# Gated Mamba scan over a context, then a top-two expert MLP

A Trainium2 kernel in raw Bass, and a series of changes to it. Each change is traced through the code, then its result is given.

Each compute engine walks five bodies of 32 slots (-1, 0, a `Fori` over 1 and 2, 3 and 4); body `b` projects batch `b + 1`, scans batch `b` and runs the expert layer of batch `b - 1`. A batch is four windows of 128 channels, and a window is eight groups of two states, which pass through the four slots of `ring`: the vector engine forms and scans them, the scalar engine makes the decays, and the pool multiplies by C. Three pairs of groups are summed through `pair_sum`, and the `y` matmuls add that sum to the last two groups. All matmul outputs share three banks of `wk`, taken in turn in the order of `JOBS`. The semaphores `filled` and `drained` order each bank, and `paired`, `pair_added`, `weighted`, `scanned` and `gated` order the scan.

## The inputs

The reference program's inputs, by name, type and shape:

~~~text
x: float32 [4, 512, 512]
ctx_1024: float32 [4, 512, 256]
g_xattn: float32 [1]
g_ffn: float32 [1]
L0_xattn_in_proj_w: float32 [512, 256]
L0_xattn_conv_w: float32 [512, 4]
L0_xattn_conv_b: float32 [512]
L0_xattn_x_proj_w: float32 [48, 512]
L0_xattn_dt_proj_w: float32 [512, 16]
L0_xattn_dt_proj_b: float32 [512]
L0_xattn_A_log: float32 [512, 16]
L0_xattn_D: float32 [512]
L0_ffn_gate_w: float32 [8, 512]
L0_ffn_wd: float32 [8, 128, 512]
L0_ffn_bd: float32 [8, 128]
L0_ffn_wu: float32 [8, 512, 128]
L0_ffn_bu: float32 [8, 512]
L0_ffn_ws_d: float32 [128, 512]
L0_ffn_bs_d: float32 [128]
L0_ffn_ws_u: float32 [512, 128]
L0_ffn_bs_u: float32 [512]
~~~

## The kernel

This version passes the check below.

~~~python
from contextlib import ExitStack
import concourse.bass as bass
from concourse import mybir
ALU = mybir.AluOpType
ACT = mybir.ActivationFunctionType
F32 = mybir.dt.float32
BF16 = mybir.dt.bfloat16
U32 = mybir.dt.uint32
P = 128
NB = 4
L = 512
DM = 512
DCTX = 256
KC = DCTX // P
NW = DM // P
NS = 16
PAIR = 2
NG = NS // PAIR
GB = NW * NG
R = 16
TAPS = 4
NX = 8
NE = NX + 1
NT = L // P
RING = 4
LAG = 2
LOW = 64
EPS = 1e-5
DMA = 16
PARTS = 3
NC = PARTS * NX
POOL_CONSTS = 8 + PARTS + NX
PICK_STEPS = 7
ROUTE_STEPS = 20
JOBS = {
    "y": [0, 8, 16, 24],
    "dt": [3, 11, 19, 27],
    "in_proj": [1, 9, 17, 21],
    "x_proj": [25],
    "mean": [3],
    "var": [5],
    "down": [5, 7, 8, 10, 11, 12, 13, 14, 15],
    "scale": [8],
    "logits": [9],
    "comb": [12],
    "mix": [13, 14, 15, 16, 16, 17, 18, 18],
    "up": [20, 22, 24, 28],
}
READS = {
    "y": [2, 10, 18, 26],
    "dt": [4.5, 12.5, 20.5, 28.5],
    "in_proj": [2.5, 10.5, 18.5, 22.5],
    "x_proj": [26.5],
    "mean": [4.5],
    "var": [6.5],
    "down": [7.5, 8.5, 9.5, 12.5, 13.5, 14.5, 15.5, 16.5, 17.5],
    "scale": [9.5],
    "logits": [10.5],
    "comb": [13.5],
    "mix": [14.5, 15.5, 16.5, 17.5, 17.5, 18.5, 19.5, 19.5],
    "up": [22.5, 24.5, 26.5, 30.5],
}
STEPS = {
    "start_up": [18, 21, 23, 26],
    "skip": [1.5, 9.5, 17.5, 25.5],
    "conv": [3.5, 11.5, 19.5, 22.5],
    "fix": [5.5, 13.5, 21.5, 29.5],
    "shares": [11.5],
    "add": [5, 7, 13, 15, 21, 23, 29, 31],
    "share_exp": [11.5],
    "square": [5.5],
    "silu_z": [4.5, 12.5, 20.5, 28.5],
    "silu_u": [4.5, 12.5, 20.5, 23.5],
    "gelu": [13.5, 16.5, 18.5],
}
UP_SPLIT = 4
GELUS = [(0, UP_SPLIT), (UP_SPLIT, 7), (7, NE)]
PAIRS = NG // 2 - 1
def windows_before(b, c):
    return is_int(b, 0) and c > 0 or b_ffn(b) and (b_scan(b) or c == 0)
def takes_part(b, name, k):
    if name == "y":
        return windows_before(b, k)
    if name in ("dt", "fix"):
        return (b_scan(b) or k == NW - 1) and not is_int(b, NB) and not (is_int(b, NB - 1) and k == NW - 1)
    if name in ("skip", "silu_z", "add"):
        return b_scan(b)
    if name in ("in_proj", "x_proj", "conv", "silu_u"):
        return b_prep(b)
    return b_ffn(b)
def due(b, time, *tables):
    return [(name, k) for table in tables for name in table for k, t in enumerate(table[name])
            if t == time and takes_part(b, name, k)]
def is_int(b, value):
    return isinstance(b, int) and b == value
def b_prep(b):
    return not (isinstance(b, int) and b >= NB - 1)
def b_ffn(b):
    return not (isinstance(b, int) and b <= 0)
def b_scan(b):
    return not (isinstance(b, int) and (b < 0 or b == NB))
def jobs_of_body(b):
    return [job for slot in range(GB) for job in due(b, slot, JOBS)]
BEFORE_FIRST = len(jobs_of_body(-1))
BEFORE_FULL = BEFORE_FIRST + len(jobs_of_body(0))
PER_FULL = len(jobs_of_body(1))
WORK_BANKS = 3
assert PER_FULL % WORK_BANKS == 0, PER_FULL
ORDER = {b: jobs_of_body(b) for b in range(-1, NB + 1)}
BEFORE = {-1: 0, 0: BEFORE_FIRST, NB: BEFORE_FULL + (NB - 2) * PER_FULL + len(ORDER[NB - 1])}
BEFORE.update({b: BEFORE_FULL + (b - 1) * PER_FULL for b in range(1, NB)})
def work(b, name, k=0):
    if isinstance(b, int):
        j = BEFORE[b] + ORDER[b].index((name, k))
        return j % WORK_BANKS, j // WORK_BANKS + 1
    j = BEFORE_FULL - PER_FULL + ORDER[1].index((name, k))
    return j % WORK_BANKS, b * (PER_FULL // WORK_BANKS) + (j // WORK_BANKS + 1)
def mamba_moe_kernel(nc, x, xT, ctxT, g_xattn, g_ffn, in_wT, conv_w, conv_b, xp_wT, dt_wT, dt_b, A_log, D,
                     gate_wT, wdT, bdT, wuT, bu, ws_dT, bs_d, ws_uT, bs_u, out):
    bc_dram = nc.dram_tensor("bc_scratch", (NB, 2 * NS, L), F32, kind="Internal").ap()
    x2_dram = nc.dram_tensor("x2_scratch", (NB, DM, L), F32, kind="Internal").ap()
    with ExitStack() as ctx:
        def sb(name, shape, dt=F32):
            return ctx.enter_context(nc.sbuf_tensor(name, shape, dt))
        def sem(name):
            return ctx.enter_context(nc.semaphore(name))
        decay = ctx.enter_context(nc.psum_tensor("decay", [P, 2, PAIR, L], F32))
        du = ctx.enter_context(nc.psum_tensor("du", [P, L], F32))
        wk = ctx.enter_context(nc.psum_tensor("wk", [P, WORK_BANKS, L], F32))
        in_w = sb("in_w", [P, KC, DM])
        xp_w = sb("xp_w", [P, NW, R + 2 * NS])
        rows_w = sb("rows_w", [LOW + NC + 1, DM])
        dt_w, b_up = rows_w[0:R, :], rows_w[LOW:LOW + NC + 1, :]
        gate_w = sb("gate_w", [P, NW, NX])
        w_down = sb("w_down", [P, NW, NE, P])
        w_up = sb("w_up", [P, NE, DM])
        conv_taps = sb("conv_taps", [P, NW, TAPS])
        conv_bias = sb("conv_bias", [P, NW])
        dt_bias = sb("dt_bias", [P, NW])
        d_skip = sb("d_skip", [P, NW])
        b_down = sb("b_down", [P, NE])
        a_neg = sb("a_neg", [P, NW, NS])
        gates = sb("gates", [P, 2])
        ident = sb("ident", [P, P])
        sel = sb("sel", [NC, NX], BF16)
        expert_no = sb("expert_no", [P, NX])
        consts = sb("consts", [P, 4])
        eps, minus_half, minus_one, one_of_dm = (consts[:, k:k + 1] for k in range(4))
        mean_w = one_of_dm.broadcast_to([P, P])
        ctx_in = sb("ctx_in", [P, KC, L])
        xpad = sb("xpad", [P, TAPS - 1 + L])
        sp_w = xpad[:, TAPS - 1:]
        u = sb("u", [P, NW + 1, L])
        rows_in = sb("rows_in", [LOW + NC + 1, L])
        x_dbl, combT = rows_in[0:R + 2 * NS, :], rows_in[LOW:LOW + NC + 1, :]
        comb_parts = sb("comb_parts", [NC, L], BF16)
        sp_e = sb("sp_e", [P, L])
        sp_l = sb("sp_l", [P, L])
        delta = sb("delta", [P, 2, L])
        bc = sb("bc", [P, NG, 2, PAIR, L])
        z = sb("z", [P, 2, L])
        z_stat = sb("z_stat", [P, 6])
        z_mv = sb("z_mv", [P, 2])
        z_ln = sb("z_ln", [P, 4])
        ring = sb("ring", [P, RING, PAIR, L])
        pair_sum = sb("pair_sum", [P, 2, PAIR, L])
        x_res = sb("x_res", [P, L])
        x2 = sb("x2", [P, NW, L])
        xc = sb("xc", [P, NW, L])
        rstd = sb("rstd", [P, L])
        h = sb("h", [P, NE, L])
        squares = h[:, NE - NW:NE, :]
        logit = sb("logit", [P, NT, NX])
        rstd_col = sb("rstd_col", [P, NT, 1])
        top = sb("top", [P, NT, NX])
        top_no = sb("top_no", [P, NT, NX], U32)
        top_f = sb("top_f", [P, NT, 2])
        share = sb("share", [P, 4, NT, 1])
        pick = sb("pick", [P, 3, NT, NX])
        part16 = sb("part16", [P, NT, NX], BF16)
        parts = sb("parts", [P, NT, PARTS, NX])
        x_out = sb("x_out", [P, 2, L])
        in_w_loaded = sem("in_w_loaded")
        ssm_loaded = sem("ssm_loaded")
        ffn_loaded = sem("ffn_loaded")
        pool_consts = sem("pool_consts")
        dve_consts = sem("dve_consts")
        act_consts = sem("act_consts")
        ctx_loaded = sem("ctx_loaded")
        z_loaded = [sem(f"z_loaded{k}") for k in range(2)]
        res_loaded = sem("res_loaded")
        u_copied = sem("u_copied")
        xdbl_stored = sem("xdbl_stored")
        b_loaded = [sem(f"b_loaded{k}") for k in range(NG)]
        c_loaded = [sem(f"c_loaded{k}") for k in range(NG)]
        x2_stored = sem("x2_stored")
        x2_loaded = [sem(f"x2_loaded{k}") for k in range(2)]
        out_stored = [sem(f"out_stored{k}") for k in range(2)]
        filled = [sem(f"filled{k}") for k in range(WORK_BANKS)]
        drained = [sem(f"drained{k}") for k in range(WORK_BANKS)]
        u_ready = sem("u_ready")
        softplus = sem("softplus")
        sp_fix = sem("sp_fix")
        sp_sum = sem("sp_sum")
        delta_ready = sem("delta_ready")
        du_ready = sem("du_ready")
        exp_ready = sem("exp_ready")
        outer_ready = sem("outer_ready")
        scanned = sem("scanned")
        weighted = sem("weighted")
        skipped = sem("skipped")
        paired = sem("paired")
        pair_added = sem("pair_added")
        conv_step = sem("conv_step")
        z_stats = sem("z_stats")
        z_scale = sem("z_scale")
        siluz_ready = sem("siluz_ready")
        gated = sem("gated")
        x2_ready = sem("x2_ready")
        squared = sem("squared")
        rstd_ready = sem("rstd_ready")
        route_step = sem("route_step")
        route_exp = sem("route_exp")
        gelu_done = sem("gelu_done")
        passed = sem("passed")
        block = ctx.enter_context(nc.Block())
        N_SSM = 8
        N_FFN = 9 + PARTS
        def wait(eng, s, value):
            if not isinstance(value, int) or value > 0:
                eng.wait_ge(s, value)
        def wait_filled(eng, b, name, k=0):
            bank, n = work(b, name, k)
            eng.wait_ge(filled[bank], n)
            return bank
        def wait_drained(eng, b, name, k=0):
            bank, n = work(b, name, k)
            eng.wait_ge(drained[bank], n)
        def apart(eng):
            eng.sem_inc(passed, 1)
        def u_place(c):
            return NW if c == NW - 1 else c
        def u_there(eng, b, c):
            if c == NW - 1:
                eng.wait_ge(u_copied, DMA * (b + 1))
            else:
                eng.wait_ge(u_ready, NW * b + c + 1)
        def each_batch(eng, body):
            body(-1)
            body(0)
            with eng.Fori(1, NB - 1) as b:
                body(b)
            body(NB - 1)
            body(NB)
        @block.sync
        def _(sp):
            def load_z(bb, c):
                wait(sp, gated, NW * bb + c - 1)
                apart(sp)
                sp.dma_start(z[:, c % 2, :], x[bb, c * P:(c + 1) * P, :]).then_inc(z_loaded[c % 2], DMA)
            def load_bc(m, g):
                wait(sp, outer_ready, GB * (m - 1) + GB - NG + g + 1)
                wait(sp, weighted, GB * (m - 1) + GB - NG + g + 1)
                apart(sp)
                for k, s in ((0, b_loaded[g]), (1, c_loaded[g])):
                    rows = bc_dram[m, k * NS + PAIR * g:k * NS + PAIR * g + PAIR, :].rearrange("n l -> (n l)")
                    sp.dma_start(bc[:, g, k].rearrange("p n l -> p (n l)"),
                                 rows.rearrange("(o f) -> o f", o=1).broadcast_to([P, PAIR * L])).then_inc(s, DMA)
            def reload_x2(m, d):
                wait(sp, x2_stored, DMA * (m + 1))
                wait(sp, out_stored[d % 2], DMA * (2 * m + d // 2 + 1))
                apart(sp)
                sp.dma_start(x_out[:, d % 2, :], x2_dram[m, d * P:(d + 1) * P, :]).then_inc(x2_loaded[d % 2], DMA)
            def store_out(b, m, d):
                wait_drained(sp, b, "up", d)
                apart(sp)
                sp.dma_start(out[m, d * P:(d + 1) * P, :], x_out[:, d % 2, :]).then_inc(out_stored[d % 2], DMA)
            for k in range(2):
                sp.sem_inc(out_stored[k], DMA)
            sp.dma_start(ctx_in[:], ctxT[0].rearrange("(k p) l -> p k l", p=P)).then_inc(ctx_loaded, DMA)
            sp.dma_start(in_w[:], in_wT.rearrange("(k p) e -> p k e", p=P)).then_inc(in_w_loaded, DMA)
            sp.dma_start(conv_taps[:], conv_w).then_inc(ssm_loaded, DMA)
            sp.dma_start(conv_bias[:], conv_b).then_inc(ssm_loaded, DMA)
            sp.dma_start(xp_w[:], xp_wT.rearrange("(c p) k -> p c k", p=P)).then_inc(ssm_loaded, DMA)
            sp.dma_start(dt_w, dt_wT).then_inc(ssm_loaded, DMA)
            sp.dma_start(dt_bias[:], dt_b).then_inc(ssm_loaded, DMA)
            sp.dma_start(a_neg[:], A_log).then_inc(ssm_loaded, DMA)
            sp.dma_start(d_skip[:], D).then_inc(ssm_loaded, DMA)
            sp.dma_start(gates[:, 0:1], g_xattn.rearrange("(o f) -> o f", o=1).broadcast_to([P, 1])).then_inc(ssm_loaded, DMA)
            load_z(0, 0)
            sp.dma_start(gates[:, 1:2], g_ffn.rearrange("(o f) -> o f", o=1).broadcast_to([P, 1])).then_inc(ffn_loaded, DMA)
            sp.dma_start(gate_w[:], gate_wT.rearrange("(k p) x -> p k x", p=P)).then_inc(ffn_loaded, DMA)
            sp.dma_start(w_down[:, :, 0:NX, :], wdT.rearrange("(k p) x j -> p k x j", p=P)).then_inc(ffn_loaded, DMA)
            sp.dma_start(w_down[:, :, NX, :], ws_dT.rearrange("(k p) j -> p k j", p=P)).then_inc(ffn_loaded, DMA)
            sp.dma_start(w_up[:, 0:NX, :], wuT).then_inc(ffn_loaded, DMA)
            sp.dma_start(w_up[:, NX, :], ws_uT).then_inc(ffn_loaded, DMA)
            sp.dma_start(b_down[:, 0:NX], bdT).then_inc(ffn_loaded, DMA)
            sp.dma_start(b_down[:, NX:NE], bs_d.rearrange("(p o) -> p o", o=1)).then_inc(ffn_loaded, DMA)
            for k in range(PARTS):
                sp.dma_start(b_up[k * NX:(k + 1) * NX, :], bu).then_inc(ffn_loaded, DMA)
            sp.dma_start(b_up[NC:NC + 1, :], bs_u.rearrange("(o d) -> o d", o=1)).then_inc(ffn_loaded, DMA)
            def copy_u(b):
                wait(sp, gated, NW * b)
                sp.wait_ge(u_ready, NW * (b + 1))
                apart(sp)
                sp.dma_start(u[:, NW, :], u[:, NW - 1, :]).then_inc(u_copied, DMA)
            def body(b):
                m = b - 1
                for c in range(NW):
                    if b_scan(b) and c == 1:
                        copy_u(b)
                    if b_ffn(b) and c == 3:
                        reload_x2(m, 2)
                        store_out(b, m, 1)
                        reload_x2(m, 3)
                    if b_scan(b):
                        if not (is_int(b, NB - 1) and c == NW - 1):
                            load_z(b + (c + 1) // NW, (c + 1) % NW) if c < NW - 1 else load_z(b + 1, 0)
                        wait(sp, x2_ready, NW * b + c)
                        apart(sp)
                        sp.dma_start(x_res[:], xT[b, c * P:(c + 1) * P, :]).then_inc(res_loaded, DMA)
                    if b_ffn(b) and c == 0:
                        wait(sp, x2_ready, NW * (m + 1))
                        apart(sp)
                        sp.dma_start(x2_dram[m].rearrange("(k p) l -> p k l", p=P), x2[:]).then_inc(x2_stored, DMA)
                    if b_ffn(b) and c == 1:
                        reload_x2(m, 0)
                        reload_x2(m, 1)
                    if b_ffn(b) and c == 2:
                        store_out(b, m, 0)
                    if b_prep(b) and c == 3:
                        wait_drained(sp, b, "x_proj")
                        apart(sp)
                        sp.dma_start(bc_dram[b + 1], x_dbl[R:R + 2 * NS, :]).then_inc(xdbl_stored, DMA)
                        sp.wait_ge(xdbl_stored, DMA * (b + 2))
                        for g in range(NG):
                            load_bc(b + 1, g)
                            if b_ffn(b) and g == 3:
                                store_out(b, m, 2)
                            if b_ffn(b) and g == 6:
                                store_out(b, m, 3)
                    elif b_ffn(b) and c == 3:
                        store_out(b, m, 2)
                        store_out(b, m, 3)
            each_batch(sp, body)
            for k in range(2):
                sp.wait_ge(out_stored[k], DMA * (2 * NB + 1))
        @block.gpsimd
        def _(pool):
            made = [0]
            def link(ins):
                made[0] += 1
                ins.then_inc(pool_consts, 1)
                pool.wait_ge(pool_consts, made[0])
            link(nc.gpsimd.memset(ident[:], 0.0))
            link(nc.gpsimd.affine_select(out=ident[:], in_=ident[:], compare_op=ALU.not_equal, fill=1.0, base=0,
                                         pattern=[[-1, P]], channel_multiplier=1))
            link(nc.gpsimd.memset(combT, 1.0))
            link(nc.gpsimd.memset(sel[:], 0.0))
            for k in range(PARTS):
                link(nc.gpsimd.affine_select(out=sel[:], in_=sel[:], compare_op=ALU.not_equal, fill=1.0, base=-k * NX,
                                             pattern=[[-1, NX]], channel_multiplier=1))
            for k, value in enumerate((EPS, -0.5, -1.0, 1.0 / DM)):
                link(nc.gpsimd.memset(consts[:, k:k + 1], value))
            for k in range(NX):
                link(nc.gpsimd.memset(expert_no[:, k:k + 1], float(k)))
            assert made[0] == POOL_CONSTS
            def softplus_sum(w, par):
                pool.wait_ge(softplus, 3 * w + 3)
                pool.wait_ge(sp_fix, 2 * w + 2)
                nc.gpsimd.tensor_tensor(sp_l[:], sp_l[:], sp_w, ALU.add).then_inc(sp_sum, 1)
                pool.wait_ge(sp_sum, w + 1)
                nc.gpsimd.tensor_tensor(delta[:, par, :], delta[:, par, :], sp_l[:], ALU.add).then_inc(delta_ready, 1)
            def z_affine(w):
                pool.wait_ge(z_stats, 2 * w + 2)
                wait(pool, siluz_ready, w)
                nc.gpsimd.tensor_tensor(z_ln[:, 0:1], z_mv[:, 1:2], eps, ALU.add)
                nc.gpsimd.tensor_tensor(z_ln[:, 1:2], z_mv[:, 0:1], minus_one, ALU.mult).then_inc(z_scale, 1)
                pool.wait_ge(z_scale, 3 * w + 1)
                nc.gpsimd.tensor_tensor(z_ln[:, 2:3], z_ln[:, 0:1], minus_half, ALU.pow).then_inc(z_scale, 1)
                pool.wait_ge(z_scale, 3 * w + 2)
                nc.gpsimd.tensor_tensor(z_ln[:, 3:4], z_ln[:, 1:2], z_ln[:, 2:3], ALU.mult).then_inc(z_scale, 1)
            def add_to_first(b, k):
                pair = PAIRS * (NW * b + k // (PAIRS - 1)) + k % (PAIRS - 1) + 1
                pool.wait_ge(paired, pair + 1)
                nc.gpsimd.tensor_tensor(pair_sum[:, 0], pair_sum[:, 0], pair_sum[:, 1], ALU.add).then_inc(pair_added, 1)
            def residual(w, c):
                pool.wait_ge(gated, w + 1)
                pool.wait_ge(res_loaded, DMA * (w + 1))
                nc.gpsimd.tensor_tensor(x2[:, c, :], x2[:, c, :], x_res[:], ALU.add).then_inc(x2_ready, 1)
            def body(b):
                for slot in range(GB):
                    c, g = slot // NG, slot % NG
                    w = NW * b + c
                    for name, k in due(b, slot, STEPS, READS):
                        if name == "add":
                            add_to_first(b, k)
                        if name == "y":
                            residual(NW * b + k - 1, (k - 1) % NW)
                    if b_scan(b):
                        i = GB * b + slot
                        if g == 1:
                            z_affine(w)
                        pool.wait_ge(scanned, i + 1)
                        if c == 0:
                            pool.wait_ge(c_loaded[g], DMA * (b + 1))
                        nc.gpsimd.tensor_tensor(ring[:, slot % RING], ring[:, slot % RING], bc[:, g, 1],
                                                ALU.mult).then_inc(weighted, 1)
                    for name, k in due(b, slot + 0.5, STEPS, READS):
                        if name == "fix":
                            softplus_sum(NW * b + k + 1, (k + 1) % 2)
            each_batch(pool, body)
        @block.scalar
        def _(act):
            act.wait_ge(ssm_loaded, DMA * N_SSM)
            nc.scalar.activation(a_neg[:], a_neg[:], ACT.Exp).then_inc(act_consts, 1)
            nc.scalar.activation(gates[:, 0:1], gates[:, 0:1], ACT.Tanh).then_inc(act_consts, 1)
            act.wait_ge(pool_consts, POOL_CONSTS)
            act.wait_ge(dve_consts, 2)
            def exps(b, c, g):
                w, i = NW * b + c, GB * b + NG * c + g
                if g == 0:
                    act.wait_ge(delta_ready, w + 1)
                wait(act, scanned, i - 1)
                for n in range(PAIR):
                    last = nc.scalar.activation(decay[:, g % 2, n, 1:L], delta[:, c % 2, 1:L], ACT.Exp,
                                                scale=a_neg[:, c, PAIR * g + n:PAIR * g + n + 1])
                last.then_inc(exp_ready, 1)
            def load_ctx(m):
                act.wait_ge(u_ready, NW * m)
                apart(act)
                nc.scalar.dma_start(ctx_in[:], ctxT[m].rearrange("(k p) l -> p k l", p=P)).then_inc(ctx_loaded, DMA)
            def in_proj_out(b, c):
                bank = wait_filled(act, b, "in_proj", c)
                wait(act, conv_step, (TAPS - 1) * (NW * (b + 1) + c))
                wait(act, sp_sum, NW * b + c + 1)
                nc.scalar.activation(xpad[:, TAPS - 1:], wk[:, bank, :], ACT.Copy)
                if not is_int(b, -1):
                    if c == NW - 1:
                        act.wait_ge(u_copied, DMA * (b + 1))
                    else:
                        act.wait_ge(skipped, NW * b + c + 1)
                nc.scalar.activation(u[:, c, :], wk[:, bank, :], ACT.Identity, scale=conv_taps[:, c, TAPS - 1:TAPS],
                                     bias=conv_bias[:, c:c + 1]).then_inc(drained[bank], 1)
            def silu_u(b, c):
                act.wait_ge(conv_step, (TAPS - 1) * (NW * (b + 1) + c + 1))
                nc.scalar.activation(u[:, c, :], u[:, c, :], ACT.Silu).then_inc(u_ready, 1)
            def silu_z(b, c):
                w = NW * b + c
                act.wait_ge(z_scale, 3 * w + 3)
                nc.scalar.activation(z[:, c % 2, :], z[:, c % 2, :], ACT.Silu, scale=z_ln[:, 2:3],
                                     bias=z_ln[:, 3:4]).then_inc(siluz_ready, 1)
            def dt_softplus(b, c):
                w, cn = NW * b + c + 1, (c + 1) % NW
                bank = wait_filled(act, b, "dt", c)
                wait(act, sp_fix, 2 * w)
                wait(act, softplus, 3 * w)
                nc.scalar.activation(sp_e[:], wk[:, bank, :], ACT.Abs, bias=dt_bias[:, cn:cn + 1]).then_inc(softplus, 1)
                wait(act, du_ready, w - 1)
                wait(act, exp_ready, NG * (w - 1))
                nc.scalar.activation(delta[:, cn % 2, :], wk[:, bank, :], ACT.Relu, bias=dt_bias[:, cn:cn + 1]).then_inc(drained[bank], 1)
                act.wait_ge(softplus, 3 * w + 1)
                nc.scalar.activation(sp_e[:], sp_e[:], ACT.Exp, scale=-1.0).then_inc(softplus, 1)
                act.wait_ge(softplus, 3 * w + 2)
                wait(act, delta_ready, w)
                nc.scalar.activation(sp_l[:], sp_e[:], ACT.Ln, bias=1.0).then_inc(softplus, 1)
            def what_is_due(b, time):
                m = b - 1
                for name, k in due(b, time, READS, STEPS):
                    if name == "in_proj":
                        in_proj_out(b, k)
                    if name == "x_proj":
                        bank = wait_filled(act, b, name)
                        wait(act, xdbl_stored, DMA * (b + 1))
                        nc.scalar.activation(x_dbl, wk[0:R + 2 * NS, bank, :], ACT.Copy).then_inc(drained[bank], 1)
                    if name == "dt":
                        dt_softplus(b, k)
                    if name == "var":
                        bank = wait_filled(act, b, name)
                        nc.scalar.activation(rstd[:], wk[:, bank, :], ACT.Ln, bias=eps).then_inc(drained[bank], 1)
                        wait_drained(act, b, name)
                        nc.scalar.activation(rstd[:], rstd[:], ACT.Exp, scale=-0.5).then_inc(rstd_ready, 1)
                    if name == "comb":
                        bank = wait_filled(act, b, name)
                        nc.scalar.activation(combT[0:NC, :], wk[0:NC, bank, :], ACT.Copy)
                        nc.scalar.activation(comb_parts[:], wk[0:NC, bank, :], ACT.Copy).then_inc(drained[bank], 1)
                    if name == "share_exp":
                        act.wait_ge(route_step, ROUTE_STEPS * m + 5)
                        nc.scalar.activation(share[:, 1], share[:, 0], ACT.Exp).then_inc(route_exp, 1)
                    if name == "square":
                        wait_drained(act, b, "mean")
                        wait(act, out_stored[(NW - 1) % 2], DMA * (2 * m + 1))
                        nc.scalar.activation(squares, xc[:], ACT.Square).then_inc(squared, 1)
                    if name == "silu_z":
                        silu_z(b, k)
                    if name == "silu_u":
                        silu_u(b, k)
                        if is_int(b, -1) and k == NW - 1:
                            load_ctx(1)
                    if name == "gelu":
                        first, end = GELUS[k]
                        for j in range(max(first, end - 3), end):
                            wait_drained(act, b, "down", j)
                        for j in range(first, end):
                            last = nc.scalar.activation(h[:, j, :], h[:, j, :], ACT.Gelu, bias=b_down[:, j:j + 1])
                        last.then_inc(gelu_done, 1)
            def body(b):
                if b_prep(b) and not is_int(b, -1) and not is_int(b, 0):
                    load_ctx(b + 1)
                for slot in range(GB):
                    what_is_due(b, slot)
                    if b_scan(b):
                        if slot < GB - 1:
                            exps(b, (slot + 1) // NG, (slot + 1) % NG)
                        elif not is_int(b, NB - 1):
                            exps(b + 1, 0, 0)
                    what_is_due(b, slot + 0.5)
                if is_int(b, -1):
                    exps(0, 0, 0)
                if is_int(b, 0):
                    act.wait_ge(ffn_loaded, DMA * N_FFN)
                    nc.scalar.activation(gates[:, 1:2], gates[:, 1:2], ACT.Tanh).then_inc(act_consts, 1)
            each_batch(act, body)
        @block.vector
        def _(dve):
            nc.vector.memset(xpad[:, 0:TAPS - 1], 0.0)
            nc.vector.memset(decay[:, :, :, 0:1], 0.0).then_inc(dve_consts, 1)
            dve.wait_ge(act_consts, 1)
            nc.vector.tensor_scalar(a_neg[:], a_neg[:], -1.0, None, ALU.mult).then_inc(dve_consts, 1)
            def delta_u(b, c):
                w = NW * b + c
                dve.wait_ge(delta_ready, w + 1)
                u_there(dve, b, c)
                wait(dve, outer_ready, NG * w)
                nc.vector.tensor_tensor(du[:], delta[:, c % 2, :], u[:, u_place(c), :], ALU.mult).then_inc(du_ready, 1)
                dve.wait_ge(du_ready, w + 1)
            def group(b, c, g):
                i = GB * b + NG * c + g
                slot = (NG * c + g) % RING
                if c == 0:
                    dve.wait_ge(b_loaded[g], DMA * (b + 1))
                if g >= RING:
                    dve.wait_ge(paired, PAIRS * (NW * b + c) + (g - RING) // 2 + 1)
                elif g >= 2 * PAIRS - RING:
                    if windows_before(b, c):
                        wait_filled(dve, b, "y", c)
                else:
                    wait(dve, paired, PAIRS * (NW * b + c - 1) + (g + NG - RING) // 2 + 1)
                nc.vector.tensor_tensor(ring[:, slot], du[:, None, :].broadcast_to([P, PAIR, L]), bc[:, g, 0],
                                        ALU.mult).then_inc(outer_ready, 1)
                dve.wait_ge(outer_ready, i + 1)
                dve.wait_ge(exp_ready, i + 1)
                states = ring[:, slot].rearrange("p n l -> p (n l)")
                nc.vector.tensor_tensor_scan(states, decay[:, g % 2].rearrange("p n l -> p (n l)"), states, 0.0,
                                             ALU.mult, ALU.add).then_inc(scanned, 1)
            def skip(b, c):
                w, slot = NW * b + c, NG * c % RING
                dve.wait_ge(weighted, NG * w + 1)
                nc.vector.scalar_tensor_tensor(ring[:, slot, 0, :], u[:, u_place(c), :], d_skip[:, c:c + 1],
                                               ring[:, slot, 0, :], ALU.mult, ALU.add).then_inc(skipped, 1)
            def add_pair(b, k):
                slot, c, r = k % RING, k // NG, k % NG // 2
                if r > 1:
                    dve.wait_ge(pair_added, (PAIRS - 1) * (NW * b + c) + r - 1)
                dve.wait_ge(weighted, GB * b + k + 2)
                if k % NG == 0:
                    dve.wait_ge(skipped, NW * b + k // NG + 1)
                nc.vector.tensor_tensor(pair_sum[:, min(r, 1)], ring[:, slot], ring[:, slot + 1], ALU.add).then_inc(paired, 1)
            def conv(b, c):
                wait_drained(dve, b, "in_proj", c)
                for k in range(TAPS - 1):
                    nc.vector.scalar_tensor_tensor(u[:, c, :], xpad[:, k:k + L], conv_taps[:, c, k:k + 1], u[:, c, :],
                                                   ALU.mult, ALU.add).then_inc(conv_step, 1)
                    if k < TAPS - 2:
                        dve.wait_ge(conv_step, (TAPS - 1) * (NW * (b + 1) + c) + k + 1)
            def stats_z(b, c):
                w = NW * b + c
                dve.wait_ge(z_loaded[c % 2], DMA * (2 * b + c // 2 + 1))
                wait(dve, z_scale, 3 * w)
                nc.vector.bn_stats(z_stat[:], z[:, c % 2, :]).then_inc(z_stats, 1)
                dve.wait_ge(z_stats, 2 * w + 1)
                apart(dve)
                nc.vector.bn_aggr(z_mv[:], z_stat[:]).then_inc(z_stats, 1)
            def gate(b, k):
                w, c = NW * b + k - 1, (k - 1) % NW
                bank = wait_filled(dve, b, "y", k)
                dve.wait_ge(siluz_ready, w + 1)
                if not is_int(b, 0) and k > 0:
                    dve.wait_ge(x2_stored, DMA * b)
                nc.vector.scalar_tensor_tensor(x2[:, c, :], wk[:, bank, :], gates[:, 0:1], z[:, c % 2, :], ALU.mult,
                                               ALU.mult).then_inc(drained[bank], 1)
                wait_drained(dve, b, "y", k)
                dve.sem_inc(gated, 1)
            def softplus_fix(b, c):
                w = NW * b + c + 1
                dve.wait_ge(softplus, 3 * w + 2)
                if b_prep(b):
                    dve.wait_ge(conv_step, (TAPS - 1) * (NW * (b + 1) + c + 1))
                nc.vector.tensor_scalar(sp_w, sp_e[:], 1.0, -1.0, ALU.add, ALU.add).then_inc(sp_fix, 1)
                dve.wait_ge(sp_fix, 2 * w + 1)
                nc.vector.scalar_tensor_tensor(sp_w, sp_w, -1.0, sp_e[:], ALU.mult, ALU.add).then_inc(sp_fix, 1)
            def centre(b):
                bank = wait_filled(dve, b, "mean")
                nc.vector.tensor_tensor(xc[:], x2[:], wk[:, bank, None, :].broadcast_to([P, NW, L]),
                                        ALU.subtract).then_inc(drained[bank], 1)
                wait_drained(dve, b, "mean")
            def down_out(b, k):
                bank = wait_filled(dve, b, "down", k)
                if k == 0:
                    dve.wait_ge(rstd_ready, b)
                nc.vector.tensor_tensor(h[:, k, :], wk[:, bank, :], rstd[:], ALU.mult).then_inc(drained[bank], 1)
            def over_experts(t):
                return t.broadcast_to([P, NT, NX])
            def linker(b, done):
                steps = [done]
                def link(ins):
                    steps[0] += 1
                    ins.then_inc(route_step, 1)
                    dve.wait_ge(route_step, ROUTE_STEPS * (b - 1) + steps[0])
                return link, steps
            def scale_out(b):
                bank = wait_filled(dve, b, "scale")
                nc.vector.tensor_copy(rstd_col[:].rearrange("p t o -> p (t o)"), wk[:, bank, 0:NT]).then_inc(drained[bank], 1)
            def pick_experts(b):
                link, steps = linker(b, 0)
                bank = wait_filled(dve, b, "logits")
                nc.vector.tensor_copy(logit[:].rearrange("p t x -> p (t x)"), wk[:, bank, 0:NT * NX]).then_inc(drained[bank], 1)
                wait_drained(dve, b, "logits")
                wait_drained(dve, b, "scale")
                link(nc.vector.tensor_tensor(logit[:], logit[:], rstd_col[:].broadcast_to([P, NT, NX]), ALU.mult))
                apart(dve)
                for t in range(NT):
                    last = nc.vector.max(top[:, t, :], logit[:, t, :])
                link(last)
                apart(dve)
                for t in range(NT):
                    last = nc.vector.max_index(top_no[:, t, :], top[:, t, :], logit[:, t, :])
                link(last)
                link(nc.vector.tensor_copy(top_f[:], top_no[:, :, 0:2]))
                link(nc.vector.tensor_tensor(share[:, 0], top[:, :, 1:2], top[:, :, 0:1], ALU.subtract))
                numbers = expert_no[:, None, :].broadcast_to([P, NT, NX])
                link(nc.vector.tensor_tensor(pick[:, 0], numbers, over_experts(top_f[:, :, 0:1]), ALU.is_equal))
                link(nc.vector.tensor_tensor(pick[:, 1], numbers, over_experts(top_f[:, :, 1:2]), ALU.is_equal))
                assert steps[0] == PICK_STEPS
            def shares(b):
                link, steps = linker(b, PICK_STEPS)
                dve.wait_ge(route_exp, b)
                link(nc.vector.tensor_scalar(share[:, 2], share[:, 1], 1.0, None, ALU.add))
                link(nc.vector.reciprocal(share[:, 2], share[:, 2]))
                link(nc.vector.tensor_tensor(share[:, 3], share[:, 1], share[:, 2], ALU.mult))
                link(nc.vector.tensor_tensor(pick[:, 0], pick[:, 0], over_experts(share[:, 2]), ALU.mult))
                link(nc.vector.tensor_tensor(pick[:, 1], pick[:, 1], over_experts(share[:, 3]), ALU.mult))
                link(nc.vector.tensor_tensor(pick[:, 2], pick[:, 0], pick[:, 1], ALU.add))
                link(nc.vector.tensor_copy(part16[:], pick[:, 2]))
                link(nc.vector.tensor_copy(parts[:, :, 0, :], part16[:]))
                link(nc.vector.tensor_tensor(pick[:, 2], pick[:, 2], parts[:, :, 0, :], ALU.subtract))
                link(nc.vector.tensor_copy(part16[:], pick[:, 2]))
                link(nc.vector.tensor_copy(parts[:, :, 1, :], part16[:]))
                link(nc.vector.tensor_tensor(parts[:, :, 2, :], pick[:, 2], parts[:, :, 1, :], ALU.subtract))
                link(nc.vector.tensor_copy(top_f[:, :, 0:1], share[:, 0]))
                assert steps[0] == ROUTE_STEPS
            def mix(b, k):
                m = b - 1
                bank = wait_filled(dve, b, "mix", k)
                dve.wait_ge(gelu_done, len(GELUS) * m + [k < end for _, end in GELUS].index(True) + 1)
                nc.vector.tensor_tensor(h[:, k, :], h[:, k, :], wk[:, bank, :], ALU.mult).then_inc(drained[bank], 1)
            def up_out(b, d):
                m = b - 1
                bank = wait_filled(dve, b, "up", d)
                dve.wait_ge(x2_loaded[d % 2], DMA * (2 * m + d // 2 + 1))
                nc.vector.scalar_tensor_tensor(x_out[:, d % 2, :], wk[:, bank, :], gates[:, 1:2], x_out[:, d % 2, :],
                                               ALU.mult, ALU.add).then_inc(drained[bank], 1)
            def what_is_due(b, time):
                for name, k in due(b, time, READS, STEPS):
                    if name == "y":
                        gate(b, k)
                    if name == "skip":
                        skip(b, k)
                    if name == "conv":
                        conv(b, k)
                    if name == "fix":
                        softplus_fix(b, k)
                    if name == "mean":
                        centre(b)
                    if name == "down":
                        down_out(b, k)
                    if name == "scale":
                        scale_out(b)
                    if name == "logits":
                        pick_experts(b)
                    if name == "shares":
                        shares(b)
                    if name == "mix":
                        mix(b, k)
                    if name == "up":
                        up_out(b, k)
            def body(b):
                for slot in range(GB):
                    c, g = slot // NG, slot % NG
                    what_is_due(b, slot)
                    if b_scan(b):
                        if g == 0:
                            delta_u(b, c)
                        group(b, c, g)
                        if g == 0:
                            stats_z(b, c)
                    if b_scan(b) and g % 2 == 0 and g > 0:
                        add_pair(b, slot - LAG)
                    what_is_due(b, slot + 0.5)
                if is_int(b, 0):
                    dve.wait_ge(act_consts, 3)
            dve.wait_ge(act_consts, 2)
            each_batch(dve, body)
        @block.tensor
        def _(pe):
            pe.wait_ge(in_w_loaded, DMA)
            def job(b, name, k):
                m = b - 1
                bank, n = work(b, name, k)
                wait(pe, drained[bank], n - 1)
                o = wk[:, bank, :]
                if name == "y":
                    pe.wait_ge(pair_added, (PAIRS - 1) * (NW * b + k))
                    for j in range(PAIR):
                        nc.tensor.matmul(o, ident[:], pair_sum[:, 0, j, :], start=j == 0, stop=False)
                    for i in range(2 * PAIRS, NG):
                        pe.wait_ge(weighted, NG * (NW * b + k - 1) + i + 1)
                        for j in range(PAIR):
                            last = nc.tensor.matmul(o, ident[:], ring[:, i % RING, j, :], start=False,
                                                    stop=i == NG - 1 and j == PAIR - 1)
                if name == "in_proj":
                    if k == 0:
                        pe.wait_ge(ctx_loaded, DMA * (b + 2))
                    for j in range(KC):
                        last = nc.tensor.matmul(o, in_w[:, j, k * P:(k + 1) * P], ctx_in[:, j, :], start=j == 0, stop=j == KC - 1)
                if name == "x_proj":
                    if is_int(b, -1):
                        pe.wait_ge(ssm_loaded, DMA * N_SSM)
                        pe.wait_ge(pool_consts, POOL_CONSTS)
                    pe.wait_ge(u_ready, NW * (b + 2))
                    for j in range(NW):
                        last = nc.tensor.matmul(o[0:R + 2 * NS, :], xp_w[:, j, :], u[:, j, :], start=j == 0, stop=j == NW - 1)
                if name == "dt":
                    if k == NW - 1:
                        wait_drained(pe, b, "x_proj")
                    kn = (k + 1) % NW
                    last = nc.tensor.matmul(o, dt_w[:, kn * P:(kn + 1) * P], x_dbl[0:R, :], start=True, stop=True)
                if name == "mean":
                    pe.wait_ge(x2_ready, NW * b)
                    for j in range(NW):
                        last = nc.tensor.matmul(o, mean_w, x2[:, j, :], start=j == 0, stop=j == NW - 1)
                if name == "var":
                    pe.wait_ge(squared, m + 1)
                    for j in range(NW):
                        last = nc.tensor.matmul(o, mean_w, squares[:, j, :], start=j == 0, stop=j == NW - 1)
                if name == "scale":
                    pe.wait_ge(rstd_ready, m + 1)
                    for t in range(NT):
                        last = nc.tensor.matmul(o[:, t:t + 1], rstd[:, t * P:(t + 1) * P], ident[:, 0:1], start=True, stop=True)
                if name == "logits":
                    for t in range(NT):
                        for j in range(NW):
                            last = nc.tensor.matmul(o[:, t * NX:(t + 1) * NX], xc[:, j, t * P:(t + 1) * P], gate_w[:, j, :],
                                                    start=j == 0, stop=j == NW - 1)
                if name == "comb":
                    pe.wait_ge(route_step, ROUTE_STEPS * b)
                    for t in range(NT):
                        last = nc.tensor.transpose(o[0:NC, t * P:(t + 1) * P],
                                                   parts[:, t].rearrange("p i x -> p (i x)"), ident[:])
                if name == "down":
                    if k == 0:
                        wait_drained(pe, b, "mean")
                    for j in range(NW):
                        last = nc.tensor.matmul(o, w_down[:, j, k, :], xc[:, j, :], start=j == 0, stop=j == NW - 1)
                if name == "mix":
                    if k == 0:
                        wait_drained(pe, b, "comb")
                    last = nc.tensor.matmul(o, sel[:, k:k + 1].broadcast_to([NC, P]), comb_parts[:], start=True, stop=True)
                if name == "up":
                    if k == 0:
                        wait_mixed(b, bank, UP_SPLIT, NX)
                        pe.wait_ge(gelu_done, len(GELUS) * b)
                    for j in range(UP_SPLIT, NE):
                        last = nc.tensor.matmul(o, w_up[:, j, k * P:(k + 1) * P], h[:, j, :], start=False, stop=j == NE - 1)
                last.then_inc(filled[bank], 1)
            def wait_mixed(b, bank, first, end):
                last = [k for k in range(first, end) if work(b, "mix", k)[0] != bank]
                if last:
                    wait_drained(pe, b, "mix", last[-1])
            def start_up(b, k):
                bank, n = work(b, "up", k)
                wait(pe, drained[bank], n - 1)
                if k == 0:
                    wait_mixed(b, bank, 0, UP_SPLIT)
                nc.tensor.matmul(wk[:, bank, :], b_up[:, k * P:(k + 1) * P], combT, start=True, stop=False)
                for j in range(UP_SPLIT):
                    nc.tensor.matmul(wk[:, bank, :], w_up[:, j, k * P:(k + 1) * P], h[:, j, :], start=False, stop=False)
            def body(b):
                for slot in range(GB):
                    for name, k in due(b, slot, JOBS, STEPS):
                        if name == "start_up":
                            start_up(b, k)
                        elif name in JOBS:
                            job(b, name, k)
                if is_int(b, 0):
                    pe.wait_ge(ffn_loaded, DMA * N_FFN)
            each_batch(pe, body)
_INS = ['x', 'xT', 'ctxT', 'g_xattn', 'g_ffn', 'in_wT', 'conv_w', 'conv_b', 'xp_wT', 'dt_wT', 'dt_b', 'A_log', 'D',
        'gate_wT', 'wdT', 'bdT', 'wuT', 'bu', 'ws_dT', 'bs_d', 'ws_uT', 'bs_u']
def kernel(x, ctx_1024, g_xattn, g_ffn, L0_xattn_in_proj_w, L0_xattn_conv_w, L0_xattn_conv_b, L0_xattn_x_proj_w,
           L0_xattn_dt_proj_w, L0_xattn_dt_proj_b, L0_xattn_A_log, L0_xattn_D, L0_ffn_gate_w, L0_ffn_wd, L0_ffn_bd,
           L0_ffn_wu, L0_ffn_bu, L0_ffn_ws_d, L0_ffn_bs_d, L0_ffn_ws_u, L0_ffn_bs_u):
    import numpy as np
    import concourse.bacc as bacc
    from concourse.bass_utils import run_bass_kernel_spmd
    def by_partition(t):
        t = np.asarray(t)
        return np.swapaxes(t.reshape((NW, P) + t.shape[1:]), 0, 1)
    laid = {
        'x': x, 'xT': np.transpose(x, (0, 2, 1)), 'ctxT': np.transpose(ctx_1024, (0, 2, 1)),
        'g_xattn': g_xattn, 'g_ffn': g_ffn, 'in_wT': np.transpose(L0_xattn_in_proj_w),
        'conv_w': by_partition(L0_xattn_conv_w), 'conv_b': by_partition(L0_xattn_conv_b), 'xp_wT': np.transpose(L0_xattn_x_proj_w),
        'dt_wT': np.transpose(L0_xattn_dt_proj_w), 'dt_b': by_partition(L0_xattn_dt_proj_b), 'A_log': by_partition(L0_xattn_A_log),
        'D': by_partition(L0_xattn_D), 'gate_wT': np.transpose(L0_ffn_gate_w), 'wdT': np.transpose(L0_ffn_wd, (2, 0, 1)),
        'bdT': np.transpose(L0_ffn_bd), 'wuT': np.transpose(L0_ffn_wu, (2, 0, 1)), 'bu': L0_ffn_bu,
        'ws_dT': np.transpose(L0_ffn_ws_d), 'bs_d': L0_ffn_bs_d, 'ws_uT': np.transpose(L0_ffn_ws_u),
        'bs_u': L0_ffn_bs_u,
    }
    nc = bacc.Bacc("TRN2", target_bir_lowering=False, num_devices=1)
    arrays, args = {}, []
    for name in _INS:
        a = np.ascontiguousarray(laid[name])
        arrays[f"in_{name}"] = a
        args.append(nc.dram_tensor(f"in_{name}", a.shape, mybir.dt.from_np(a.dtype), kind="ExternalInput").ap())
    out = nc.dram_tensor("out_T", (NB, DM, L), F32, kind="ExternalOutput").ap()
    mamba_moe_kernel(nc, *args, out)
    r = run_bass_kernel_spmd(nc, [arrays], core_ids=[0])
    return np.ascontiguousarray(np.transpose(r.results[0]["out_T"], (0, 2, 1)))
~~~

## The check

Each version is built for the chip and then run in the instruction-level simulator with its race detector on. The run must end, and the outputs must be finite and agree with the reference within bounds. A version can fail by a data race (a PSUM bank conflict among them), a semaphore race, a deadlock, NaN or inf, wrong values, a read of memory that it has not written, or a refusal by the build. The simulator fills memory that was never written with NaN and refuses most reads of bytes that still belong to an earlier tile.

## Change 1, to the kernel above

~~~diff
--- before.py
+++ after.py
@@ -33,7 +33,7 @@
 PICK_STEPS = 7
 ROUTE_STEPS = 20
 JOBS = {
-    "y": [0, 8, 16, 24],
+    "y": [1, 9, 17, 25],
     "dt": [3, 11, 19, 27],
     "in_proj": [1, 9, 17, 21],
     "x_proj": [25],
@@ -47,7 +47,7 @@
     "up": [20, 22, 24, 28],
 }
 READS = {
-    "y": [2, 10, 18, 26],
+    "y": [3, 11, 19, 27],
     "dt": [4.5, 12.5, 20.5, 28.5],
     "in_proj": [2.5, 10.5, 18.5, 22.5],
     "x_proj": [26.5],
@@ -541,9 +541,8 @@
                     dve.wait_ge(b_loaded[g], DMA * (b + 1))
                 if g >= RING:
                     dve.wait_ge(paired, PAIRS * (NW * b + c) + (g - RING) // 2 + 1)
-                elif g >= 2 * PAIRS - RING:
-                    if windows_before(b, c):
-                        wait_filled(dve, b, "y", c)
+                elif windows_before(b, c) and g >= 2 * PAIRS - RING:
+                    wait_filled(dve, b, "y", c)
                 else:
                     wait(dve, paired, PAIRS * (NW * b + c - 1) + (g + NG - RING) // 2 + 1)
                 nc.vector.tensor_tensor(ring[:, slot], du[:, None, :].broadcast_to([P, PAIR, L]), bc[:, g, 0],
~~~

The change runs each `y` job and its read one slot later and folds the `windows_before` test into the `elif` of `group`, so other cases reach the final `else`. Two things are to be checked: whether every `paired` count that `group` waits for is reached by an `add_pair` issued earlier, and whether each `y` job finds its `wk` bank drained without waiting on work behind `group`.

`windows_before(0, 0)` is False: `c` is 0, and `b_ffn(0)` is False. In window 0 the new `elif` therefore fails for every `g`, and groups 0 to 3 all reach the final `else`. Its value is `PAIRS * (NW * b + c - 1) + (g + NG - RING) // 2 + 1` with `PAIRS` 3. Groups 0 and 1 get -3 + 3 = 0, which `wait` skips. Group 2 gets -3 + 4 = 1, so the vector engine waits for `paired` to reach 1. Only `add_pair` increments `paired`, and the first call, `add_pair(0, 0)`, stands after `group(0, 0, 2)` in slot 2 of the same queue. The engine waits for its own later instruction.

The banks are not the obstacle. `y` 1 of body 0 is job 8 and follows job 5, `dt` 3 of body -1, which was read before any scan. The rest stops behind group 2. `scanned` stays at 2, so `exps(0, 0, 4)` waits for 3 and the pool stops. `y` 1 waits for `pair_added` 2, no `gate` runs, and `load_z(0, 2)` waits for `gated` 1.

Verdict: it deadlocks.

Result: the version deadlocked.

~~~text
DeadlockException: Deadlock detected!
simulate(): machine quiescent with 45 timeline(s) still parked — deadlock:
  core 0 I-114: parked on SemWait { wait: SyncWait { sync_type: semaphore, id: 156, ant_name: Some("gated"), wait_mode: sem_ge_imm, wait_value: Some(1), wait_reg: None }, receive_overhead_ns: 0 }
  core 0 I-1248: parked on SemWait { wait: SyncWait { sync_type: semaphore, id: 147, ant_name: Some("scanned"), wait_mode: sem_ge_imm, wait_value: Some(3), wait_reg: None }, receive_overhead_ns: 8 }
  core 0 I-1249: parked on DeviceAcquire { device: Engine { engine: Activation, component: WAIT_STAGE }, role: OTHER, parts: DeviceParts { mask: 65535, mode: 0 } }
  core 0 I-1251: parked on DeviceAcquire { device: Engine { engine: Activation, component: WAIT_STAGE }, role: OTHER, parts: DeviceParts { mask: 65535, mode: 0 } }
[cut]
~~~

## Change 2, to the kernel above

~~~diff
--- before.py
+++ after.py
@@ -19,6 +19,7 @@
 GB = NW * NG
 R = 16
 TAPS = 4
+PADDED = TAPS - 1 + L
 NX = 8
 NE = NX + 1
 NT = L // P
@@ -33,7 +34,7 @@
 PICK_STEPS = 7
 ROUTE_STEPS = 20
 JOBS = {
-    "y": [0, 8, 16, 24],
+    "y": [1, 9, 17, 25],
     "dt": [3, 11, 19, 27],
     "in_proj": [1, 9, 17, 21],
     "x_proj": [25],
@@ -47,7 +48,7 @@
     "up": [20, 22, 24, 28],
 }
 READS = {
-    "y": [2, 10, 18, 26],
+    "y": [3, 11, 19, 27],
     "dt": [4.5, 12.5, 20.5, 28.5],
     "in_proj": [2.5, 10.5, 18.5, 22.5],
     "x_proj": [26.5],
~~~

The change defines a constant `PADDED` and moves each `y` job and its read one slot later. Two things are to be checked: whether `pair_sum[:, 0]` and the `ring` slots that `y` reads stay unwritten until its matmuls finish, and whether every `drained` wait in the new bank order of `wk` is met by a read that does not itself depend on the waiting job.

`y` reads `pair_sum[:, 0]` and, through `range(2 * PAIRS, NG)`, groups 6 and 7 in ring slots 2 and 3. It now runs at slot 1 of the next window, where groups 0 and 1 write ring slots 0 and 1. Group 2 meets `wait_filled(dve, b, "y", c)` first, and `filled` rises with the last `y` matmul; the Trainium skill's TensorE page has matmuls complete in program order. `add_pair` with `r` 0 stands behind that wait, and `add_to_first` needs the following pair's `paired`. Both operands stay intact.

In a full body `y` takes indices 0, 9, 25 and 35 of 39. The jobs three places before the last three are `down` 1, `mix` 2 and `in_proj` 3, read at 8.5, 16.5 and 22.5, ahead of the group waits at slots 10, 18 and 26. `y` 0 follows a job read in the previous body. Of the jobs now ahead of `y`, `mix` 4 has the least margin: it needs the read of `down` 8 at 17.5, still before 18. Body 0's `y` jobs follow `dt` 3, `y` 1 and `in_proj` 2, read at 28.5 of body -1, 11 and 18.5. In body 3, `y` 1, 2 and 3 follow `down` 1, `mix` 2 and `up` 0, read at 8.5, 16.5 and 22.5. Every bank is returned without the waiting job.

Verdict: it passes the check.

Result: the version passed the check.

## Change 3, on top of change 2

This one passes the check and is taken as given; a later change starts from it.

~~~diff
--- before.py
+++ after.py
@@ -19,7 +19,6 @@
 GB = NW * NG
 R = 16
 TAPS = 4
-PADDED = TAPS - 1 + L
 NX = 8
 NE = NX + 1
 NT = L // P
~~~

## Change 4, on top of change 3

~~~diff
--- before.py
+++ after.py
@@ -559,8 +559,11 @@
                 nc.vector.scalar_tensor_tensor(ring[:, slot, 0, :], u[:, u_place(c), :], d_skip[:, c:c + 1],
                                                ring[:, slot, 0, :], ALU.mult, ALU.add).then_inc(skipped, 1)
             def add_pair(b, k):
-                slot, c, r = k % RING, k // NG, k % NG // 2
-                if r > 1:
+                slot, c, r = k % RING, k // NG, k // 2 % PAIRS
+                if r == 0:
+                    if windows_before(b, c):
+                        wait_filled(dve, b, "y", c)
+                elif r > 1:
                     dve.wait_ge(pair_added, (PAIRS - 1) * (NW * b + c) + r - 1)
                 dve.wait_ge(weighted, GB * b + k + 2)
                 if k % NG == 0:
~~~

The change computes `r` in `add_pair` as `k // 2 % PAIRS` and adds a wait on the `y` fill for the pair with `r == 0`. Two things are to be checked: whether `r` equals the pair's place within its window for every `k` passed, and whether `pair_sum[:, 0]` is rewritten only after the tensor engine has read the previous window's sum.

`add_pair` is called at `g` 2, 4 and 6 with `k = slot - LAG`, so window `c` passes `k` = 8c, 8c + 2 and 8c + 4. With `PAIRS` 3, `k // 2 % PAIRS` gives 0, 1, 2 in window 0, where 4c is 0. In window 1 the values of `k // 2` are 4, 5 and 6, and `r` is 1, 2, 0. The pair's place and `r` part there.

In slot 12 the second pair of window 1, `k` 10, has `r` 2 and waits for `pair_added` 2 * 1 + 2 - 1 = 3. Window 0 gave two increments. The third is the pool's `add_to_first(0, 2)` at slot 13, with `pair` 4 and a wait for `paired` 5. Window 0 made three pairs and `k` 8 the fourth; the fifth is the `k` 10 pair that is waiting. Each engine waits for the other.

For the second place, `k` 8 with `r` 1 goes to `pair_sum[:, 1]`, so `pair_sum[:, 0]` keeps window 0's sum. That wrong sum is never reached: `y` 2 waits for `pair_added` 4.

Verdict: it deadlocks.

Result: the version deadlocked.

~~~text
DeadlockException: Deadlock detected!
simulate(): machine quiescent with 44 timeline(s) still parked — deadlock:
  core 0 I-120: parked on SemWait { wait: SyncWait { sync_type: semaphore, id: 156, ant_name: Some("gated"), wait_mode: sem_ge_imm, wait_value: Some(2), wait_reg: None }, receive_overhead_ns: 0 }
  core 0 I-1318: parked on SemWait { wait: SyncWait { sync_type: semaphore, id: 147, ant_name: Some("scanned"), wait_mode: sem_ge_imm, wait_value: Some(14), wait_reg: None }, receive_overhead_ns: 8 }
  core 0 I-1319: parked on DeviceAcquire { device: Engine { engine: Activation, component: WAIT_STAGE }, role: OTHER, parts: DeviceParts { mask: 65535, mode: 0 } }
  core 0 I-1321: parked on DeviceAcquire { device: Engine { engine: Activation, component: WAIT_STAGE }, role: OTHER, parts: DeviceParts { mask: 65535, mode: 0 } }
[cut]
~~~

## Change 5, on top of change 2

~~~diff
--- before.py
+++ after.py
@@ -67,16 +67,21 @@
     "conv": [3.5, 11.5, 19.5, 22.5],
     "fix": [5.5, 13.5, 21.5, 29.5],
     "shares": [11.5],
-    "add": [5, 7, 13, 15, 21, 23, 29, 31],
+    "add": [1, 5, 7, 9, 13, 15, 17, 21, 23, 25, 29, 31],
     "share_exp": [11.5],
     "square": [5.5],
     "silu_z": [4.5, 12.5, 20.5, 28.5],
     "silu_u": [4.5, 12.5, 20.5, 23.5],
     "gelu": [13.5, 16.5, 18.5],
 }
+PROLOGUE = {
+    ("job", "in_proj"): [0, 1, 2, 3], ("job", "x_proj"): [6],
+    ("step", "in_proj"): [1.5, 2.5, 3.5, 4.5], ("step", "x_proj"): [7],
+    ("step", "conv"): [2.5, 3.5, 4.5, 5.5], ("step", "silu_u"): [3, 4, 5, 6],
+}
 UP_SPLIT = 4
 GELUS = [(0, UP_SPLIT), (UP_SPLIT, 7), (7, NE)]
-PAIRS = NG // 2 - 1
+PAIRS = NG // 2
 def windows_before(b, c):
     return is_int(b, 0) and c > 0 or b_ffn(b) and (b_scan(b) or c == 0)
 def takes_part(b, name, k):
@@ -239,6 +244,10 @@
             eng.wait_ge(drained[bank], n)
         def apart(eng):
             eng.sem_inc(passed, 1)
+        def padded(b, c):
+            if not is_int(b, -1):
+                return xpad[:]
+            return h[:].rearrange("p k l -> p (k l)")[:, c * PADDED:(c + 1) * PADDED]
         def u_place(c):
             return NW if c == NW - 1 else c
         def u_there(eng, b, c):
@@ -382,8 +391,8 @@
                 pool.wait_ge(z_scale, 3 * w + 2)
                 nc.gpsimd.tensor_tensor(z_ln[:, 3:4], z_ln[:, 1:2], z_ln[:, 2:3], ALU.mult).then_inc(z_scale, 1)
             def add_to_first(b, k):
-                pair = PAIRS * (NW * b + k // (PAIRS - 1)) + k % (PAIRS - 1) + 1
-                pool.wait_ge(paired, pair + 1)
+                pair = PAIRS * (NW * b + k // (PAIRS - 1)) + k % (PAIRS - 1)
+                pool.wait_ge(paired, pair + (k % (PAIRS - 1) > 0))
                 nc.gpsimd.tensor_tensor(pair_sum[:, 0], pair_sum[:, 0], pair_sum[:, 1], ALU.add).then_inc(pair_added, 1)
             def residual(w, c):
                 pool.wait_ge(gated, w + 1)
@@ -433,9 +442,10 @@
                 nc.scalar.dma_start(ctx_in[:], ctxT[m].rearrange("(k p) l -> p k l", p=P)).then_inc(ctx_loaded, DMA)
             def in_proj_out(b, c):
                 bank = wait_filled(act, b, "in_proj", c)
-                wait(act, conv_step, (TAPS - 1) * (NW * (b + 1) + c))
-                wait(act, sp_sum, NW * b + c + 1)
-                nc.scalar.activation(xpad[:, TAPS - 1:], wk[:, bank, :], ACT.Copy)
+                if not is_int(b, -1):
+                    act.wait_ge(conv_step, (TAPS - 1) * (NW * (b + 1) + c))
+                    act.wait_ge(sp_sum, NW * b + c + 1)
+                nc.scalar.activation(padded(b, c)[:, TAPS - 1:], wk[:, bank, :], ACT.Copy)
                 if not is_int(b, -1):
                     if c == NW - 1:
                         act.wait_ge(u_copied, DMA * (b + 1))
@@ -560,8 +570,11 @@
                 nc.vector.scalar_tensor_tensor(ring[:, slot, 0, :], u[:, u_place(c), :], d_skip[:, c:c + 1],
                                                ring[:, slot, 0, :], ALU.mult, ALU.add).then_inc(skipped, 1)
             def add_pair(b, k):
-                slot, c, r = k % RING, k // NG, k % NG // 2
-                if r > 1:
+                slot, c, r = k % RING, k // NG, k // 2 % PAIRS
+                if r == 0:
+                    if windows_before(b, c):
+                        wait_filled(dve, b, "y", c)
+                elif r > 1:
                     dve.wait_ge(pair_added, (PAIRS - 1) * (NW * b + c) + r - 1)
                 dve.wait_ge(weighted, GB * b + k + 2)
                 if k % NG == 0:
@@ -570,7 +583,7 @@
             def conv(b, c):
                 wait_drained(dve, b, "in_proj", c)
                 for k in range(TAPS - 1):
-                    nc.vector.scalar_tensor_tensor(u[:, c, :], xpad[:, k:k + L], conv_taps[:, c, k:k + 1], u[:, c, :],
+                    nc.vector.scalar_tensor_tensor(u[:, c, :], padded(b, c)[:, k:k + L], conv_taps[:, c, k:k + 1], u[:, c, :],
                                                    ALU.mult, ALU.add).then_inc(conv_step, 1)
                     if k < TAPS - 2:
                         dve.wait_ge(conv_step, (TAPS - 1) * (NW * (b + 1) + c) + k + 1)
@@ -705,8 +718,12 @@
                         group(b, c, g)
                         if g == 0:
                             stats_z(b, c)
-                    if b_scan(b) and g % 2 == 0 and g > 0:
-                        add_pair(b, slot - LAG)
+                    if slot % 2 == 0:
+                        k = slot - LAG
+                        if k >= 0 and b_scan(b):
+                            add_pair(b, k)
+                        elif k < 0 and b_ffn(b):
+                            add_pair(b - 1, GB + k)
                     what_is_due(b, slot + 0.5)
                 if is_int(b, 0):
                     dve.wait_ge(act_consts, 3)
@@ -723,12 +740,7 @@
                 if name == "y":
                     pe.wait_ge(pair_added, (PAIRS - 1) * (NW * b + k))
                     for j in range(PAIR):
-                        nc.tensor.matmul(o, ident[:], pair_sum[:, 0, j, :], start=j == 0, stop=False)
-                    for i in range(2 * PAIRS, NG):
-                        pe.wait_ge(weighted, NG * (NW * b + k - 1) + i + 1)
-                        for j in range(PAIR):
-                            last = nc.tensor.matmul(o, ident[:], ring[:, i % RING, j, :], start=False,
-                                                    stop=i == NG - 1 and j == PAIR - 1)
+                        last = nc.tensor.matmul(o, ident[:], pair_sum[:, 0, j, :], start=j == 0, stop=j == PAIR - 1)
                 if name == "in_proj":
                     if k == 0:
                         pe.wait_ge(ctx_loaded, DMA * (b + 2))
@@ -738,8 +750,8 @@
                     if is_int(b, -1):
                         pe.wait_ge(ssm_loaded, DMA * N_SSM)
                         pe.wait_ge(pool_consts, POOL_CONSTS)
-                    pe.wait_ge(u_ready, NW * (b + 2))
                     for j in range(NW):
+                        pe.wait_ge(u_ready, NW * (b + 1) + j + 1)
                         last = nc.tensor.matmul(o[0:R + 2 * NS, :], xp_w[:, j, :], u[:, j, :], start=j == 0, stop=j == NW - 1)
                 if name == "dt":
                     if k == NW - 1:
~~~

The change sums all four pairs of a window through `pair_sum`, finishing in the next window, and places the first body's padded convolution input in `h`. Two things are to be checked: whether the `add` steps that `takes_part` admits match the pairs made, first and last bodies included, and whether the leading `TAPS - 1` columns of each `h` window are zero before `conv` reads them.

`"add"` now lists 12 times, three per window, and `k` 0 at slot 1 closes the window before. `takes_part` still admits them by `b_scan(b)` alone. In body 0, `add_to_first(0, 0)` waits for `paired` 0 and reads `pair_sum` before `add_pair(0, 0)` of slot 2 writes it. In body 4 no add is admitted, although `add_pair(b - 1, GB + k)` makes the last window's fourth pair there. The steps and pairs do not match, but this is met second: the pool first waits in slot 0 of body 0 for `scanned` 1, which the vector engine raises behind all of body -1 in its strict FIFO queue.

In body -1, `padded(-1, 0)` is columns 0 to 514 of flattened `h`. `in_proj_out` copies into `[:, TAPS - 1:]`, columns 3 to 514. The start memset covers `xpad[:, 0:TAPS - 1]`, not `h`, and `b_ffn(-1)` is False, so no expert step writes `h`. `due` never consults `PROLOGUE`, so `conv(-1, 0)` runs at 3.5. Its first tap reads columns 0 to 511, and columns 0, 1 and 2 of `h` were never written.

Verdict: it reads memory that it has not written, or goes out of bounds.

Result: the version read memory that it had not written, or went out of bounds.

~~~text
RuntimeError: Attempt to read data for sbuf tensor h (id: 42) accessed memory that's partially uninitialized
~~~
